# A change to a kernel

A Trainium2 kernel in raw Bass. Each change is traced through the code before it is run; then its result is given, and at the end why.

## The inputs

From the reference program:

~~~python
kernel_name = 'mk_adaln_ffn_d1_seqx_r2_9873a9'
~~~

The reference program's inputs, by name, type and shape:

~~~text
x: float32 [8, 512, 2048]
itok_B_3_7: int32 [8]
L0_cond_A: float32 [8, 2048, 16]
L0_cond_B: float32 [8, 16, 2048]
L0_ffn_weight: float32 [2048, 2048]
L0_ffn_bias: float32 [2048]
L0_ffn_gate_w: float32 [8, 2048]
L0_ffn_in_channel_scale: float32 [8, 2048]
L0_ffn_out_channel_scale: float32 [8, 2048]
~~~

## The kernel

This version passes the check below. Parts that the changes do not touch are left out, as marked.

~~~python
from contextlib import ExitStack
import concourse.bass as bass
from concourse import mybir
P = 128
F32 = mybir.dt.float32
F16 = mybir.dt.float16
BF16 = mybir.dt.bfloat16
I32 = mybir.dt.int32
ALU = mybir.AluOpType
ACT = mybir.ActivationFunctionType
AX = mybir.AxisListType
def adaln_ffn(nc, x, ids, lora_a, lora_b, weight, bias, gate_w, ics, ocs, out):
    NB, S, H = x.shape
    NA, O, R = lora_a.shape
    E = gate_w.shape[0]
    C = H // P
    T = S // P
    QW = 512
    Q = O // QW
    CQ = C // Q
    RE = R * E
    BW = R + E
    CT = 32
    PARTS = 3
    K2 = PARTS * PARTS * E
    UN = Q * T
    WT = O // P
    HALF = C // 2
    OSB = 4
    XTB = 4
    assert CQ * CT == P and BW <= CT and XTB == CQ
    assert RE == P and NA * R == P and H == O and Q * CQ == C and CQ == T == 4 and NB == 8
    x_v = x.rearrange("b (t p) h -> b p t h", p=P)
    out_v = out.rearrange("b (t p) h -> b p t h", p=P)
    a_v = lora_a.rearrange("a (p c) r -> p a (c r)", c=C)
    w_v = weight.rearrange("(w p) h -> w p h", p=P)
    gate_v = gate_w.rearrange("e (p c) -> p e c", c=C)
    ics_v = ics.rearrange("e (p c) -> p e c", c=C)
    with ExitStack() as ctx:
        def sb(name, shape, dt):
            return ctx.enter_context(nc.sbuf_tensor(name, shape, dt))
        def ps(name, shape, dt):
            return ctx.enter_context(nc.psum_tensor(name, shape, dt))
        def sem(name):
            return ctx.enter_context(nc.semaphore(name))
        wt = sb("sign_w_T", [P, C, O], F16)
# ... lines 47 to 59 left out
        pT = sb("p_T", [P, 2, T, P], F32)
        rT = sb("r_T", [K2, 2, T, P], BF16)
        scaled = sb("scaled", [P, OSB, QW], F32)
        sgn = scaled[:].rearrange("p n q -> p (n q)")[:, 0:H].bitcast(F16).rearrange("p (n h) -> p n h", n=2)
        brows = m
# ... lines 65 to 76 left out
        unow = sb("unscale_now", [P, 2], F32)
# ... lines 78 to 88 left out
        mx = sb("logit_max", [P, T], F32)
        ex = sb("exps", [P, T, E], F32)
        sm = sb("exp_sum", [P, T], F32)
        rs = sb("exp_sum_inv", [P, T], F32)
        rt = sb("routing", [P, T, E], F32)
        rd = sb("routing_rest", [P, T, E], F32)
        rparts = sb("routing_parts", [P, T, PARTS, PARTS, E], BF16)
        pn = sb("p_rows", [P, T, R, E], F32)
        ofull = pT[:, 0, 0, :]
        op16 = [pT[:, 0, 1 + i, 0:P // 2].bitcast(BF16) for i in range(PARTS)]
        accs = pn[:].rearrange("p t r e -> p (t r e)")
        fold = sb("tile_fold", [P, BW], F32)
        psM = ps("ps_m", [P, 2, QW], F32)
        psT = ps("ps_x_T", [P, 2, QW], F32)
        psPre = ps("ps_pre", [P, 2, QW], F32)
        psOs = ps("ps_oscale", [P, QW], F32)
        psP = ps("ps_p_T", [P, T, P], F32)
        psA = psP[:].rearrange("p t n -> p (t n)")
        psB = [psM[:, 0], psM[:, 1], psT[:, 0], psT[:, 1]]
        acc = psA[:, 0:T * BW].rearrange("p (t w) -> p t w", t=T)
        psR = psT[:, 0, 0:QW // 2].bitcast(BF16).rearrange("p (t n) -> p t n", t=T)
        psR0 = psOs[:, 0:QW // 2].bitcast(BF16).rearrange("p (t n) -> p t n", t=T)
        psW = [psPre[:, 0].bitcast(F16).rearrange("p (c n) -> p c n", c=HALF),
               psOs[:].bitcast(F16).rearrange("p (c n) -> p c n", c=HALF)]
        ids_in = sem("ids_in")
        number_ok = sem("number_ok")
        sort_step = sem("sort_step")
        order_ok = sem("order_ok")
# ... lines 117 to 146 left out
        bc_ok = sem("bc_ok")
# ... lines 148 to 159 left out
        m_done = sem("m_done")
        m_ok = sem("m_ok")
# ... lines 162 to 168 left out
        pre_done = sem("pre_done")
        os_done = sem("os_done")
        oscale_ok = sem("oscale_ok")
        mul_done = sem("mul_done")
        xbias_ok = sem("xbias_ok")
        out_ok = sem("out_ok")
        pool_out_ok = sem("pool_out_ok")
        block = ctx.enter_context(nc.Block())
        FIRST = {1: 5, 2: 7, 3: 8, 4: 10, 5: 11, 6: 12, 7: 14, 11: 16, 12: 17, 13: 18, 14: 19}
        SECOND = {0: 4, 1: 6, 3: 9, 6: 13, 7: 15}
        assert sorted([*FIRST.values(), *SECOND.values()]) == list(range(CQ, C + CQ))
        GROUP = {1: 0, 3: 1, 6: 2, 8: 3}
        FOLD = 8
        TAKE = FOLD + 1
        PTR = UN - 1
        GSLOT = {1: 0, 3: 1, 5: 2, 7: 3}
        SOFT = {FOLD: ([], ["max"]), FOLD + 1: (["shift"], []), FOLD + 2: (["sum"], ["inverse", "routing"]),
                FOLD + 3: (["rows", "part 0"], ["rest 0", "part 1"]), FOLD + 4: (["rest 1", "part 2"], [])}
        SOFTMAX_OPS = [op for s in sorted(SOFT) for ops in SOFT[s] for op in ops]
        X_LOAD = {4: 0, 5: 1, 8: 2, 12: 3}
        EVAC = {4: [0, 1], 5: [2, 3], 6: [4, 5], **{w: [w - 1] for w in range(7, WT)}}
        SPLIT = {1: 0, 2: 1, 4: 2, 5: 3, **{8 + n: Q + n for n in range(Q)}}
        M_PARTS = {12: [8, 9], 13: [10], 14: [11], 15: []}
        POOL_T = 2
        def dve_tiles(s):
            return sum(i % T != POOL_T for i in range(s + 1))
        def unit(table, s, ahead, ahead2):
            u = table.get(s)
            return None if u is None or not (ahead if u < C else ahead2) else u
        class Step:
            def __init__(self, j, par):
                self.j, self.par = j, par
            def at(self, per, c):
                if isinstance(self.j, int):
                    return per * (2 * self.j + self.par) + c
                return self.j * (2 * per) + (per * self.par + c)
            def half(self, per, c):
                return self.j * per + c
        def steps(eng, body):
            with eng.Fori(0, NB // 2 - 1) as j:
                body(Step(j, 0), True, True)
                body(Step(j, 1), True, True)
            body(Step(NB // 2 - 1, 0), True, False)
            body(Step(NB // 2 - 1, 1), False, False)
        @block.sync
        def _(sp):
            def entry(dram, k):
                at = order[0:1, k:k + 1] if isinstance(k, int) else order[0:1, bass.ds(k, 1)]
                b = sp.value_load(at, min_val=0, max_val=NB - 1)
                return dram[bass.ds(b, 1)].rearrange("b p t h -> (b p) t h")
            def load_x(src, par, q):
                sp.dma_start(xb[:, par, :, q * QW:(q + 1) * QW],
                             src[:, :, q * QW:(q + 1) * QW]).then_inc(x_in[par][q], 16)
            sp.dma_start(idrow[:], ids.rearrange("(a b) -> a b", a=1)).then_inc(ids_in, 16)
            for w in range(WT):
                if w == 1:
                    sp.dma_start(icss[:], ics_v).then_inc(ics_in, 16)
                    sp.dma_start(acol[:].rearrange("p a c r -> p a (c r)"), a_v).then_inc(a_in, 16)
                    sp.dma_start(gate[:], gate_v).then_inc(gate_in, 16)
                    sp.dma_start(brows[:], lora_b.rearrange("a r i -> (a r) i")).then_inc(b_in, 16)
                if w == 2:
                    sp.wait_ge(order_ok, 3)
# ... lines 231 to 249 left out
            def last_block(k, here, q):
                for t in range(T):
                    if q == Q - 1 or t == T - 1:
                        sp.wait_ge(out_ok, k.at(UN, OSB + dve_tiles(T * q + t)))
                        if t >= POOL_T:
                            sp.wait_ge(pool_out_ok, q + 1)
                    if q == Q - 1:
                        sp.dma_start(here[:, t:t + 1, q * QW:(q + 1) * QW],
                                     xb[:, k.par, t:t + 1, q * QW:(q + 1) * QW]).then_inc(stored[k.par][q], 16)
                if q < Q - 1:
                    sp.dma_start(here[:, :, q * QW:(q + 1) * QW],
                                 xb[:, k.par, :, q * QW:(q + 1) * QW]).then_inc(stored[k.par][q], 16)
            def body(k, ahead, ahead2):
                here = entry(out_v, k.at(1, 0))
                after = entry(x_v, k.at(1, 2)) if ahead2 else None
                for q in range(Q):
                    if not ahead:
                        last_block(k, here, q)
                        continue
                    sp.wait_ge(out_ok, k.at(UN, OSB + T * (q + 1)))
                    sp.dma_start(here[:, :, q * QW:(q + 1) * QW],
                                 xb[:, k.par, :, q * QW:(q + 1) * QW]).then_inc(stored[k.par][q], 16)
                    if ahead2:
                        sp.wait_ge(stored[k.par][q], k.half(16, 16))
                        load_x(after, k.par, q)
# ... lines 275 to 280 left out
        def _(pool):
            nc.gpsimd.memset(ident[:], 0.0).then_inc(ident_ok, 1)
            pool.wait_ge(ident_ok, 1)
            nc.gpsimd.affine_select(out=ident[:], in_=ident[:], compare_op=ALU.not_equal, fill=1.0, base=0,
                                    pattern=[[-1, P]], channel_multiplier=1).then_inc(ident_ok, 1)
            pool.wait_ge(ident_ok, 2)
            nc.gpsimd.tensor_copy(ident16[:], ident[:]).then_inc(ident_ok, 1)
            nc.gpsimd.tensor_copy(identb[:], ident[:]).then_inc(ident_ok, 1)
            nc.gpsimd.iota(number[:], pattern=[[1, NB]], base=0, channel_multiplier=0).then_inc(number_ok, 1)
            nc.gpsimd.memset(bcur[:], 0.0).then_inc(bcur_zero, 1)
            for jj in range(CQ):
                sl = slice(jj * CT, jj * CT + BW)
                if jj == 0:
                    nc.gpsimd.tensor_copy(fold[:], ident[:, sl]).then_inc(fold_ok, 1)
                else:
                    pool.wait_ge(fold_ok, jj)
                    nc.gpsimd.tensor_tensor(fold[:], fold[:], ident[:, sl], ALU.add).then_inc(fold_ok, 1)
            pool.wait_ge(gate_in, 16)
            pool.wait_ge(bcur_zero, 1)
            nc.gpsimd.tensor_copy(bcur[:, 0, :, 0:E], gate[:].rearrange("p e c -> p c e")).then_inc(gcols_ok, 1)
            pool.wait_ge(max_ok, 2)
            nc.gpsimd.partition_all_reduce(allmax[:], absmax[:], P, bass.bass_isa.ReduceOp.max).then_inc(allmax_ok, 1)
            pool.wait_ge(scale_ok, 1)
            nc.gpsimd.tensor_tensor(icss[:], icss[:], upscale[:, NA:NA + 1].unsqueeze(2).broadcast_to([P, E, C]),
                                    ALU.mult).then_inc(ics_scaled, 1)
            pool.wait_ge(ics_scaled, 1)
            def adapter_of(k):
                at = adapter[0:1, k:k + 1] if isinstance(k, int) else adapter[0:1, bass.ds(k, 1)]
                return pool.value_load(at, min_val=0, max_val=NA - 1)
            def scale_for(a, count, before):
                if before is not None:
                    pool.wait_ge(gfull_ok, before)
                nc.gpsimd.tensor_tensor(icsb[:], icss[:].rearrange("p e c -> p (e c)"),
                                        upscale[:, bass.ds(a, 1)].broadcast_to([P, E * C]), ALU.mult).then_inc(icsb_ok, 1)
                pool.wait_ge(icsb_ok, count)
            def g_full(a, grp):
                cols = acol[:, bass.ds(a, 1)].rearrange("p a c r -> p (a c) r")[:, grp * CQ:(grp + 1) * CQ, :]
                nc.gpsimd.tensor_tensor(gtmp[:, grp % 2].rearrange("p c (r e) -> p c r e", e=E),
                                        cols.unsqueeze(3).broadcast_to([P, CQ, R, E]),
                                        icsb[:].rearrange("p (e c) -> p c e", e=E)[:, grp * CQ:(grp + 1) * CQ]
                                        .unsqueeze(2).broadcast_to([P, CQ, R, E]), ALU.mult).then_inc(gfull_ok, 1)
            def take_weights(a, par):
                nc.gpsimd.tensor_copy(bcur[:, par, :, 0:BW],
                                      bc[:, :, bass.ds(a, 1), :].rearrange("p c a w -> p c (a w)")).then_inc(bcur_ok, 1)
                nc.gpsimd.tensor_copy(unow[:, par:par + 1], unscale[:, bass.ds(a, 1)]).then_inc(bcur_ok, 1)
            pool.wait_ge(order_ok, 3)
            a01 = [adapter_of(0), adapter_of(1)]
            for b in range(2):
                for grp in range(Q):
                    if grp == 0:
                        scale_for(a01[b], b + 1, Q * b if b else None)
                    if 4 * b + grp >= 2:
                        pool.wait_ge(glow_ok, 4 * b + grp - 1)
                    g_full(a01[b], grp)
                    if 4 * b + grp == 1:
                        pool.wait_ge(bc_ok, 2)
                        take_weights(a01[0], 0)
                        take_weights(a01[1], 1)
            pool.wait_ge(bias_in, 16)
            def body(k, ahead, ahead2):
                if ahead2:
                    a = adapter_of(k.at(1, 2))
                for s in range(UN):
                    q, t = divmod(s, T)
                    if s == 0:
                        pool.wait_ge(xtr_done, k.at(UN, UN))
                    xs = xb[:, k.par, t, q * QW:(q + 1) * QW]
                    nc.gpsimd.tensor_tensor(xs, xs, biasb[:, q * QW:(q + 1) * QW], ALU.add).then_inc(xbias_ok, 1)
                    if ahead2 and s == TAKE:
                        pool.wait_ge(oscale_ok, k.at(UN, 2))
                        take_weights(a, k.par)
                    if ahead2 and s in GSLOT:
                        grp = GSLOT[s]
                        pool.wait_ge(glow_ok, k.at(Q, 2 * Q + grp - 1))
                        if grp == 0:
                            scale_for(a, k.at(1, 3), k.at(Q, 2 * Q))
                        g_full(a, grp)
                if not ahead:
                    pool.wait_ge(xbias_ok, k.at(UN, UN))
                    for q in range(Q):
                        s = T * q + POOL_T
                        pool.wait_ge(mul_done, k.at(UN, s + 3))
                        xs = xb[:, k.par, POOL_T, q * QW:(q + 1) * QW]
                        nc.gpsimd.tensor_tensor(xs, xs, scaled[:, s % OSB], ALU.add).then_inc(pool_out_ok, 1)
            steps(pool, body)
        @block.scalar
        def _(act):
            def g_high(par, grp):
                nc.scalar.activation(g[:, par, 0, grp * CQ:(grp + 1) * CQ, :], gtmp[:, grp % 2], ACT.Copy).then_inc(ghigh_ok, 1)
            def evac_x(u, tr, free):
                act.wait_ge(xtr_done, tr)
                if free is not None:
                    act.wait_ge(bx_done, free)
                nc.scalar.activation(xT[:, u % XTB], psT[:, u % 2, :].rearrange("p (t n) -> p t n", t=T), ACT.Copy).then_inc(xT_ok, 1)
            def evac_m(par, q):
                return nc.scalar.activation(m[:, q * QW:(q + 1) * QW], psM[:, q % 2, :], ACT.Copy, scale=unow[:, par:par + 1])
            def exps(count):
                act.wait_ge(exp_in, count)
                nc.scalar.activation(ex[:], ex[:], ACT.Exp).then_inc(exp_ok, 1)
            def evac_acc(count):
                act.wait_ge(bx_done, count)
                nc.scalar.activation(accs, psA, ACT.Copy).then_inc(acc_ok, 1)
            def evac_pr(par, count, psR=psR):
                act.wait_ge(pr_done, count)
                nc.scalar.activation(pT[:, par], psP[:], ACT.Copy).then_inc(pT_ok, 1)
                nc.scalar.activation(rT[:, par], psR[0:K2], ACT.Copy).then_inc(rT_ok, 1)
            for w in range(WT):
                act.wait_ge(w_in[w % 4], 16 * (w // 4 + 1))
                if w >= 2:
                    act.wait_ge(wtr_done, 2 * (w - 1))
                nc.scalar.activation(sgn[:, w % 2, :], xb[:, 1, w % 4, :], ACT.Sign).then_inc(sign_ok, 1)
                for u in EVAC.get(w, []):
                    evac_x(u, u + 1, u // CQ if u >= XTB else None)
                if w in SPLIT:
                    n = SPLIT[w]
                    act.wait_ge(gfull_ok, n + 1)
                    g_high(n // Q, n % Q)
                if w >= 8 and w % 4 == 0:
                    if w == 8:
                        act.wait_ge(btr_done, Q)
                        act.wait_ge(bcur_ok, 4)
                    q = w // 4 - 2
                    act.wait_ge(m_done, q + 1)
                    evac_m(0, q).then_inc(m_ok, 1)
            evac_x(C - 1, C, Q - 1)
            evac_acc(Q)
            act.wait_ge(m_done, Q - 1)
            evac_m(0, Q - 2).then_inc(m_ok, 1)
            exps(1)
            evac_x(C, C + 1, Q)
            evac_x(C + 1, C + 2, Q)
            act.wait_ge(m_done, Q)
            evac_m(0, Q - 1).then_inc(m_ok, 1)
            nc.scalar.activation(scaled[0:1, 0, 0:1], ident[0:1, 0:1], ACT.Copy).then_inc(oscale_ok, 1)
            act.wait_ge(ostack_in, 16 * K2 // E)
            evac_pr(0, 1, psR0)
            for u in (C + 2, C + 3):
                evac_x(u, u + 1, Q)
            def body(k, ahead, ahead2):
                if ahead:
                    k1 = k.at(1, 1)
                    at = isnew[0:1, k1:k1 + 1] if isinstance(k1, int) else isnew[0:1, bass.ds(k1, 1)]
                    new = act.value_load(at, min_val=0, max_val=1)
                for s in range(UN):
                    q, t = divmod(s, T)
                    if ahead and s == FOLD:
                        evac_acc(k.at(Q, 2 * Q))
                    if ahead and s == FOLD + 2:
                        exps(k.at(1, 2))
                    u = unit(FIRST, s, ahead, ahead2)
                    if u is not None:
                        evac_x(u, k.at(C, C + u + 1), k.at(Q, Q + u // CQ))
                    if ahead and s == PTR:
                        evac_pr(1 - k.par, k.at(1, 2))
                    act.wait_ge(os_done, k.at(UN, s + 1))
                    if ahead or s < OSB:
                        act.wait_ge(out_ok, k.at(UN, s + 1))
                    elif t == POOL_T:
                        act.wait_ge(pool_out_ok, q)
                    else:
                        act.wait_ge(out_ok, k.at(UN, OSB + dve_tiles(s - OSB)))
                    nc.scalar.activation(scaled[:, s % OSB, :], psOs[:], ACT.Copy).then_inc(oscale_ok, 1)
                    u = unit(SECOND, s, ahead, ahead2)
                    if u is not None:
                        evac_x(u, k.at(C, C + u + 1), k.at(Q, Q + u // CQ))
                    if ahead2 and s - 1 in GSLOT:
                        grp = GSLOT[s - 1]
                        act.wait_ge(gfull_ok, k.at(Q, 2 * Q + grp + 1))
                        g_high(k.par, grp)
                    if ahead:
                        if q >= 1 and t == 0 or s == UN - 1:
                            with act.If(new == 1):
                                act.wait_ge(pre_done, k.at(UN, s + 1))
                                for qq in ([q - 1] if t == 0 else [Q - 1]):
                                    evac_m(1 - k.par, qq)
            act.wait_ge(order_ok, 3)
            steps(act, body)
        @block.vector
        def _(dve):
            V = nc.vector
            def sort_entries():
                steps_done = [0]
                def link(i):
                    steps_done[0] += 1
                    i.then_inc(sort_step, 1)
                    dve.wait_ge(sort_step, steps_done[0])
                def along(a):
                    return a.unsqueeze(1).broadcast_to([1, NB, NB])
                def across(a):
                    return a.unsqueeze(2).broadcast_to([1, NB, NB])
                dve.wait_ge(number_ok, 1)
                dve.wait_ge(ids_in, 16)
                V.tensor_copy(idf[:], idrow[:])
                link(V.tensor_copy(numberf[:], number[:]))
# ... lines 475 to 486 left out
            def split_oscale():
                dve.wait_ge(ocs_in, 16)
                V.tensor_copy(op16[0], ofull).then_inc(opart_ok, 1)
                dve.wait_ge(opart_ok, 1)
                V.tensor_tensor(ofull, ofull, op16[0], ALU.subtract).then_inc(osplit, 1)
                dve.wait_ge(osplit, 1)
                V.tensor_copy(op16[1], ofull).then_inc(opart_ok, 1)
                dve.wait_ge(opart_ok, 2)
                V.tensor_tensor(op16[2], ofull, op16[1], ALU.subtract).then_inc(opart_ok, 1)
            def evac_w(w):
                for half in range(2):
                    dve.wait_ge(wtr_done, 2 * w + half + 1)
                    V.tensor_copy(wt[:, half * HALF:(half + 1) * HALF, w * P:(w + 1) * P], psW[half]).then_inc(wt_ok, 1)
            def g_low(par, grp, count):
                dve.wait_ge(ghigh_ok, count)
                sl = slice(grp * CQ, (grp + 1) * CQ)
                V.tensor_tensor(g[:, par, 1, sl, :], gtmp[:, grp % 2], g[:, par, 0, sl, :], ALU.subtract).then_inc(glow_ok, 1)
            sort_entries()
            evac_w(0)
            dve.wait_ge(ics_in, 16)
            V.tensor_reduce(absmax[:, NA:NA + 1], icss[:].rearrange("p e c -> p (e c)"), AX.X, ALU.max,
                            apply_absolute_value=True).then_inc(max_ok, 1)
            dve.wait_ge(a_in, 16)
            V.tensor_reduce(absmax[:, 0:NA], acol[:].rearrange("p a c r -> p a (c r)"), AX.X, ALU.max,
                            apply_absolute_value=True).then_inc(max_ok, 1)
            V.tensor_copy(achunks.rearrange("p c (a r) -> p a c r", a=NA), acol[:]).then_inc(achunks_ok, 1)
            dve.wait_ge(ident_ok, 4)
            V.tensor_reduce(diag[:], ident[:].rearrange("p (a r) -> p a r", r=R), AX.X, ALU.add).then_inc(prep, 1)
            dve.wait_ge(allmax_ok, 1)
            V.tensor_scalar(allmax[:], allmax[:], 2.0 ** -100, None, ALU.max).then_inc(prep, 1)
            dve.wait_ge(prep, 2)
            V.tensor_scalar(pow2[:].bitcast(I32), allmax[:].bitcast(I32), 0x7F800000, None,
                            ALU.bitwise_and).then_inc(prep, 1)
            dve.wait_ge(prep, 3)
            V.reciprocal(upscale[:], pow2[:]).then_inc(prep, 1)
            V.tensor_scalar(unscale[:], pow2[:, 0:NA], pow2[:, NA:NA + 1], 2.0 ** -13, ALU.mult, ALU.mult).then_inc(prep, 1)
            dve.wait_ge(prep, 4)
            V.tensor_scalar(upscale[:, 0:NA], upscale[:, 0:NA], 2.0 ** 7, None, ALU.mult).then_inc(prep, 1)
            V.tensor_scalar(upscale[:, NA:NA + 1], upscale[:, NA:NA + 1], 2.0 ** 6, None, ALU.mult).then_inc(scale_ok, 1)
            dve.wait_ge(gtiles_done, 1)
            V.tensor_copy(accs[:, 0:P], psA[:, 0:P]).then_inc(gtiles_ok, 1)
            for n in range(Q):
                dve.wait_ge(btr_done, n + 1)
                V.tensor_copy(bc[:, n * CQ:(n + 1) * CQ, :, 0:R],
                              psB[n].rearrange("p (c a r) -> p c a r", c=CQ, a=NA)).then_inc(bt_ok, 1)
            evac_w(1)
            dve.wait_ge(ga_done, 1)
            V.tensor_copy(ga[:], psP[:, 0, 0:E]).then_inc(prep, 1)
            dve.wait_ge(prep, 7)
            V.tensor_tensor(rw[:], ga[:].unsqueeze(1).broadcast_to([P, NA, E]),
                            diag[:].unsqueeze(2).broadcast_to([P, NA, E]), ALU.mult).then_inc(rw_ok, 1)
            g_low(0, 0, 1)
            for n in range(2):
                dve.wait_ge(bcmm_done, n + 1)
                V.tensor_copy(bc[:, n * HALF:(n + 1) * HALF, :, R:BW],
                              psM[:, n, :].rearrange("p (c a e) -> p c a e", c=HALF, a=NA)).then_inc(bc_ok, 1)
            evac_w(2)
            g_low(0, 1, 2)
            CH = 8
            def softmax(b, op):
                def after(c):
                    dve.wait_ge(chain, b(CH, c))
                logits, bx = acc[:, :, R:BW], acc[:, :, 0:R]
                def parts(i, src):
                    return V.tensor_copy(rparts[:, :, i], src[:].unsqueeze(2).broadcast_to([P, T, PARTS, E]))
                if op == "max":
                    dve.wait_ge(fold_done, b(1, 1))
                    V.tensor_reduce(mx[:], logits, AX.X, ALU.max).then_inc(chain, 1)
                if op == "shift":
                    after(1)
                    V.tensor_tensor(ex[:], logits, mx[:].unsqueeze(2).broadcast_to([P, T, E]),
                                    ALU.subtract).then_inc(exp_in, 1)
                if op == "sum":
                    dve.wait_ge(exp_ok, b(1, 1))
                    V.tensor_reduce(sm[:], ex[:], AX.X, ALU.add).then_inc(chain, 1)
                if op == "inverse":
                    after(2)
                    V.reciprocal(rs[:], sm[:]).then_inc(chain, 1)
                if op == "routing":
                    after(3)
                    V.tensor_tensor(rt[:], ex[:], rs[:].unsqueeze(2).broadcast_to([P, T, E]),
                                    ALU.mult).then_inc(chain, 1)
                if op == "rows":
                    after(4)
                    V.tensor_tensor(pn[:], bx.unsqueeze(3).broadcast_to([P, T, R, E]),
                                    rt[:].unsqueeze(2).broadcast_to([P, T, R, E]), ALU.mult).then_inc(rp_ok, 1)
                if op == "part 0":
                    parts(0, rt).then_inc(chain, 1)
                if op == "rest 0":
                    after(5)
                    V.tensor_tensor(rd[:], rt[:], rparts[:, :, 0, 0, :], ALU.subtract).then_inc(chain, 1)
                if op == "part 1":
                    after(6)
                    parts(1, rd).then_inc(chain, 1)
                if op == "rest 1":
                    after(7)
                    V.tensor_tensor(rd[:], rd[:], rparts[:, :, 1, 0, :], ALU.subtract).then_inc(chain, 1)
                if op == "part 2":
                    after(8)
                    parts(2, rd).then_inc(rp_ok, 1)
# ... lines 587 to 593 left out
            fixed = lambda per, c: c
            for op in SOFTMAX_OPS:
                softmax(fixed, op)
            def body(k, ahead, ahead2):
                nxt = lambda per, c: k.at(per, per + c)
                def add_tile(s):
                    q, t = divmod(s, T)
                    if not ahead and t == POOL_T:
                        return
                    dve.wait_ge(mul_done, k.at(UN, s + 3))
                    dve.wait_ge(xbias_ok, k.at(UN, s + 1))
                    xs = xb[:, k.par, t, q * QW:(q + 1) * QW]
                    V.tensor_tensor(xs, xs, scaled[:, s % OSB], ALU.add).then_inc(out_ok, 1)
                for s in range(UN):
                    q, t = divmod(s, T)
                    first, second = SOFT.get(s, ([], [])) if ahead else ([], [])
                    dve.wait_ge(pre_done, k.at(UN, s + 1))
                    dve.wait_ge(oscale_ok, k.at(UN, s + 2))
                    V.tensor_tensor(scaled[:, s % OSB], psPre[:, s % 2], scaled[:, s % OSB], ALU.mult).then_inc(mul_done, 1)
                    for op in first:
                        softmax(nxt, op)
                    if s >= 1:
                        add_tile(s - 1)
                    if ahead2 and s - 2 in GSLOT:
                        grp = GSLOT[s - 2]
                        g_low(k.par, grp, k.at(Q, 2 * Q + grp + 1))
                    for op in second:
                        softmax(nxt, op)
                add_tile(UN - 1)
            V.memset(mx[:, 0:1], 0.0).then_inc(out_ok, OSB)
            V.memset(mx[:, 1:2], 0.0).then_inc(mul_done, 2)
            steps(dve, body)
        @block.tensor
        def _(pe):
            mm = nc.tensor.matmul
            def transpose_x(u, par, loaded, free):
                if loaded is not None:
                    pe.wait_ge(x_in[par][u // CQ], loaded)
                if free is not None:
                    pe.wait_ge(xT_ok, free)
                for t in range(T):
                    i = nc.tensor.transpose(psT[:, u % 2, t * P:(t + 1) * P], xb[:, par, t, u * P:(u + 1) * P],
                                            ident[:])
                i.then_inc(xtr_done, 1)
            def product_x(grp, par, ready):
                pe.wait_ge(xT_ok, ready)
                for jj in range(CQ):
                    i = mm(psA[jj * CT:(jj + 1) * CT, :], bcur[:, par, grp * CQ + jj, :],
                           xT[:, jj].rearrange("p t n -> p (t n)"), start=(grp == 0), stop=(grp == Q - 1))
                i.then_inc(bx_done, 1)
            def fold_tiles(ready):
                pe.wait_ge(acc_ok, ready)
                for t in range(T):
                    i = mm(acc[:, t, :], accs[:, t * P:(t + 1) * P], fold[:], start=True, stop=True)
                i.then_inc(fold_done, 1)
            def product_m(q, t, par, free=None, tell=False):
                if t == 0 and free is not None:
                    pe.wait_ge(m_ok, free)
                for c in range(t * CQ, (t + 1) * CQ):
                    for part in range(2):
                        i = mm(psM[:, q % 2, :], g[:, par, part, c, :], wt[:, c, q * QW:(q + 1) * QW],
                               start=(c == 0 and part == 0), stop=(c == C - 1 and part == 1))
                if t == T - 1 and tell:
                    i.then_inc(m_done, 1)
            def transpose_pr(ready, free, psR=psR):
                pe.wait_ge(rp_ok, ready)
                if free is not None:
                    pe.wait_ge(xT_ok, free)
                for t in range(T):
                    nc.tensor.transpose(psP[:, t, :], pn[:, t].rearrange("p r e -> p (r e)"), ident[:])
                for t in range(T):
                    i = nc.tensor.transpose(psR[0:K2, t, :], rparts[:, t].rearrange("p i j e -> p (i j e)"), identb[:])
                i.then_inc(pr_done, 1)
            def transpose_w(w):
                pe.wait_ge(sign_ok, w + 1)
                for half in range(2):
                    if w >= 1:
                        pe.wait_ge(wt_ok, 2 * (w - 1) + half + 1)
                    for c in range(HALF):
                        i = nc.tensor.transpose(psW[half][:, c, :],
                                                sgn[:, w % 2, half * HALF + c:H:C], ident16[:])
                    i.then_inc(wtr_done, 1)
# ... lines 676 to 687 left out
                if c % CQ == CQ - 1:
                    i.then_inc(btr_done, 1)
            transpose_w(1)
            pe.wait_ge(gtiles_ok, 1)
            pe.wait_ge(fold_ok, CQ)
            mm(psA[:, 0:E], accs[:, 0:P], fold[:, 0:E], start=True, stop=True).then_inc(ga_done, 1)
            pe.wait_ge(rw_ok, 1)
            pe.wait_ge(bt_ok, Q)
            for c in range(C):
                i = mm(psM[:, c // HALF, (c % HALF) * NA * E:(c % HALF + 1) * NA * E], brows[:, c * P:(c + 1) * P],
                       rw[:].rearrange("p a e -> p (a e)"), start=True, stop=True)
                if c % HALF == HALF - 1:
                    i.then_inc(bcmm_done, 1)
            transpose_w(2)
            transpose_w(3)
            transpose_x(0, 0, 16, None)
            transpose_x(1, 0, None, None)
            def transpose_x0(u):
                transpose_x(u, 0, 16 if u % CQ == 0 else None, u - 1)
            def transpose_x1(u):
                transpose_x(u, 1, 16 if u == 0 else None, C + u - 1)
            for w in range(4, WT + 4):
# ... lines 710 to 712 left out
                    transpose_w(w)
                for n in M_PARTS.get(w, [w - 4]):
                    q, t = divmod(n, T)
                    if t == 0:
                        pe.wait_ge(wt_ok, 2 * T * (q + 1))
                        if q == 0:
                            pe.wait_ge(bc_ok, 2)
                    if q == 0:
                        pe.wait_ge(glow_ok, t + 1)
                    product_m(q, t, 0, q - 1 if q >= 2 else None, tell=True)
                if w == 5:
                    pe.wait_ge(bcur_ok, 2)
                    product_x(0, 0, CQ)
                if w in (2 * CQ, 3 * CQ, C - 1):
                    grp = Q - 1 if w == C - 1 else w // CQ - 1
                    product_x(grp, 0, CQ * (grp + 1))
                for u in {4: [2, 3], 5: [4, 5], 6: [6]}.get(w, []):
                    transpose_x0(u)
                if w == WT + 2:
                    transpose_x1(0)
                    transpose_x1(1)
                if w == WT:
                    fold_tiles(1)
            transpose_pr(2, None, psR0)
            transpose_x1(2)
            transpose_x1(3)
            pe.wait_ge(m_ok, Q)
            pe.wait_ge(order_ok, 3)
            pe.wait_ge(ostack_in, 16 * K2 // E)
            def body(k, ahead, ahead2):
                def slots(make_m):
                    for s in range(UN):
                        q, t = divmod(s, T)
                        sl = slice(q * QW, (q + 1) * QW)
                        def transpose(table):
                            u = unit(table, s, ahead, ahead2)
                            if u is None:
                                return
                            if u < C:
                                loaded = k.half(16, 16 + 16 * k.par) if u % CQ == 0 else None
                                transpose_x(u, 1 - k.par, loaded, k.at(C, C + u - 1))
                            else:
                                loaded = k.half(16, 32) if u == C else None
                                transpose_x(u - C, k.par, loaded, k.at(C, C + u - 1))
                        if ahead and s in GROUP:
                            if GROUP[s] == 0:
                                pe.wait_ge(bcur_ok, k.at(2, 4))
                            product_x(GROUP[s], 1 - k.par, k.at(C, C + CQ * (GROUP[s] + 1)))
                        transpose(FIRST)
                        if ahead and s == PTR:
                            transpose_pr(k.at(2, 4), k.at(C, 2 * C + CQ - 1) if ahead2 else None)
                        if make_m and s == UN - 1:
                            product_m(q, t, 1 - k.par)
                        if s == 0:
                            pe.wait_ge(pT_ok, k.at(1, 1))
                            pe.wait_ge(rT_ok, k.at(1, 1))
                        pe.wait_ge(oscale_ok, k.at(UN, s + 1))
                        mm(psOs[:], rT[:, k.par, t, :], oparts[:, sl], start=True, stop=True).then_inc(os_done, 1)
                        pe.wait_ge(mul_done, k.at(UN, s + 1))
                        mm(psPre[:, s % 2], pT[:, k.par, t, :], m[:, sl], start=True, stop=True).then_inc(pre_done, 1)
                        transpose(SECOND)
                        if make_m and s < UN - 1:
                            if s == 0:
                                pe.wait_ge(glow_ok, k.at(Q, 2 * Q))
                            product_m(q, t, 1 - k.par)
                        if ahead and s == FOLD:
                            fold_tiles(k.at(1, 2))
                if ahead:
                    k1 = k.at(1, 1)
                    at = isnew[0:1, k1:k1 + 1] if isinstance(k1, int) else isnew[0:1, bass.ds(k1, 1)]
                    new = pe.value_load(at, min_val=0, max_val=1)
                    with pe.If(new == 1):
                        slots(True)
                    with pe.Else():
                        slots(False)
                else:
                    slots(False)
            steps(pe, body)
_INS = ['x', 'itok_B_3_7', 'L0_cond_A', 'L0_cond_B', 'L0_ffn_weight', 'L0_ffn_bias', 'L0_ffn_gate_w',
        'L0_ffn_in_channel_scale', 'L0_ffn_out_channel_scale']
def kernel(**inputs):
# ... lines 794 to 799 left out
    for name in _INS:
        a = _np.ascontiguousarray(inputs[name])
        arrays[f"in_{name}_dram"] = a
        args.append(nc.dram_tensor(f"in_{name}_dram", a.shape, _mybir.dt.from_np(a.dtype), kind="ExternalInput").ap())
    shape = inputs['x'].shape
    args.append(nc.dram_tensor("out_0_dram", shape, _mybir.dt.float32, kind="ExternalOutput").ap())
# ... lines 806 to 809 left out
~~~

## The check

Each version is built for the chip and then run in the instruction-level simulator with its race detector on. The run must end, and the outputs must be finite and agree with the reference within bounds. A version can fail by a data race, a semaphore race, a deadlock, NaN or inf, wrong values, a read of memory that it has not written, or a refusal by the build. The simulator fills memory that was never written with NaN and refuses most reads of bytes that still belong to an earlier tile.

## Change 1, to the kernel above

~~~diff
--- before.py
+++ after.py
@@ -27,6 +27,7 @@
     WT = O // P
     HALF = C // 2
     OSB = 4
+    NPRE = 3
     XTB = 4
     assert CQ * CT == P and BW <= CT and XTB == CQ
     assert RE == P and NA * R == P and H == O and Q * CQ == C and CQ == T == 4 and NB == 8
@@ -98,13 +99,14 @@
         op16 = [pT[:, 0, 1 + i, 0:P // 2].bitcast(BF16) for i in range(PARTS)]
         accs = pn[:].rearrange("p t r e -> p (t r e)")
         fold = sb("tile_fold", [P, BW], F32)
-        psM = ps("ps_m", [P, 2, QW], F32)
+        psM = ps("ps_m", [P, QW], F32)
         psT = ps("ps_x_T", [P, 2, QW], F32)
-        psPre = ps("ps_pre", [P, 2, QW], F32)
+        psPre = ps("ps_pre", [P, NPRE, QW], F32)
         psOs = ps("ps_oscale", [P, QW], F32)
         psP = ps("ps_p_T", [P, T, P], F32)
         psA = psP[:].rearrange("p t n -> p (t n)")
-        psB = [psM[:, 0], psM[:, 1], psT[:, 0], psT[:, 1]]
+        psM2 = [psM[:], psPre[:, NPRE - 1]]
+        psB = [*psM2, psT[:, 0], psT[:, 1]]
         acc = psA[:, 0:T * BW].rearrange("p (t w) -> p t w", t=T)
         psR = psT[:, 0, 0:QW // 2].bitcast(BF16).rearrange("p (t n) -> p t n", t=T)
         psR0 = psOs[:, 0:QW // 2].bitcast(BF16).rearrange("p (t n) -> p t n", t=T)
@@ -190,6 +192,9 @@
         SPLIT = {1: 0, 2: 1, 4: 2, 5: 3, **{8 + n: Q + n for n in range(Q)}}
         M_PARTS = {12: [8, 9], 13: [10], 14: [11], 15: []}
         POOL_T = 2
+        def bank(k, s):
+            return (s + k.par) % NPRE
+        M_CHUNKS = {1: range(0, 5), 2: range(5, 10), 3: range(10, C)}
         def dve_tiles(s):
             return sum(i % T != POOL_T for i in range(s + 1))
         def unit(table, s, ahead, ahead2):
@@ -359,7 +364,7 @@
                     pool.wait_ge(xbias_ok, k.at(UN, UN))
                     for q in range(Q):
                         s = T * q + POOL_T
-                        pool.wait_ge(mul_done, k.at(UN, s + 3))
+                        pool.wait_ge(mul_done, k.at(UN, s + OSB + 1))
                         xs = xb[:, k.par, POOL_T, q * QW:(q + 1) * QW]
                         nc.gpsimd.tensor_tensor(xs, xs, scaled[:, s % OSB], ALU.add).then_inc(pool_out_ok, 1)
             steps(pool, body)
@@ -372,8 +377,8 @@
                 if free is not None:
                     act.wait_ge(bx_done, free)
                 nc.scalar.activation(xT[:, u % XTB], psT[:, u % 2, :].rearrange("p (t n) -> p t n", t=T), ACT.Copy).then_inc(xT_ok, 1)
-            def evac_m(par, q):
-                return nc.scalar.activation(m[:, q * QW:(q + 1) * QW], psM[:, q % 2, :], ACT.Copy, scale=unow[:, par:par + 1])
+            def evac_m(par, q, src=psM[:]):
+                return nc.scalar.activation(m[:, q * QW:(q + 1) * QW], src, ACT.Copy, scale=unow[:, par:par + 1])
             def exps(count):
                 act.wait_ge(exp_in, count)
                 nc.scalar.activation(ex[:], ex[:], ACT.Exp).then_inc(exp_ok, 1)
@@ -401,16 +406,16 @@
                         act.wait_ge(bcur_ok, 4)
                     q = w // 4 - 2
                     act.wait_ge(m_done, q + 1)
-                    evac_m(0, q).then_inc(m_ok, 1)
+                    evac_m(0, q, psM2[q % 2]).then_inc(m_ok, 1)
             evac_x(C - 1, C, Q - 1)
             evac_acc(Q)
             act.wait_ge(m_done, Q - 1)
-            evac_m(0, Q - 2).then_inc(m_ok, 1)
+            evac_m(0, Q - 2, psM2[(Q - 2) % 2]).then_inc(m_ok, 1)
             exps(1)
             evac_x(C, C + 1, Q)
             evac_x(C + 1, C + 2, Q)
             act.wait_ge(m_done, Q)
-            evac_m(0, Q - 1).then_inc(m_ok, 1)
+            evac_m(0, Q - 1, psM2[(Q - 1) % 2]).then_inc(m_ok, 1)
             nc.scalar.activation(scaled[0:1, 0, 0:1], ident[0:1, 0:1], ACT.Copy).then_inc(oscale_ok, 1)
             act.wait_ge(ostack_in, 16 * K2 // E)
             evac_pr(0, 1, psR0)
@@ -433,12 +438,10 @@
                     if ahead and s == PTR:
                         evac_pr(1 - k.par, k.at(1, 2))
                     act.wait_ge(os_done, k.at(UN, s + 1))
-                    if ahead or s < OSB:
-                        act.wait_ge(out_ok, k.at(UN, s + 1))
-                    elif t == POOL_T:
+                    if not ahead and s >= OSB and t == POOL_T:
                         act.wait_ge(pool_out_ok, q)
                     else:
-                        act.wait_ge(out_ok, k.at(UN, OSB + dve_tiles(s - OSB)))
+                        act.wait_ge(mul_done, k.at(UN, s + 1))
                     nc.scalar.activation(scaled[:, s % OSB, :], psOs[:], ACT.Copy).then_inc(oscale_ok, 1)
                     u = unit(SECOND, s, ahead, ahead2)
                     if u is not None:
@@ -539,7 +542,7 @@
             for n in range(2):
                 dve.wait_ge(bcmm_done, n + 1)
                 V.tensor_copy(bc[:, n * HALF:(n + 1) * HALF, :, R:BW],
-                              psM[:, n, :].rearrange("p (c a e) -> p c a e", c=HALF, a=NA)).then_inc(bc_ok, 1)
+                              psM2[n].rearrange("p (c a e) -> p c a e", c=HALF, a=NA)).then_inc(bc_ok, 1)
             evac_w(2)
             g_low(0, 1, 2)
             CH = 8
@@ -600,16 +603,18 @@
                     q, t = divmod(s, T)
                     if not ahead and t == POOL_T:
                         return
-                    dve.wait_ge(mul_done, k.at(UN, s + 3))
+                    dve.wait_ge(mul_done, k.at(UN, s + OSB + 1))
                     dve.wait_ge(xbias_ok, k.at(UN, s + 1))
                     xs = xb[:, k.par, t, q * QW:(q + 1) * QW]
-                    V.tensor_tensor(xs, xs, scaled[:, s % OSB], ALU.add).then_inc(out_ok, 1)
+                    V.tensor_tensor(xs, psPre[:, bank(k, s)], xs, ALU.add).then_inc(out_ok, 1)
                 for s in range(UN):
                     q, t = divmod(s, T)
                     first, second = SOFT.get(s, ([], [])) if ahead else ([], [])
                     dve.wait_ge(pre_done, k.at(UN, s + 1))
                     dve.wait_ge(oscale_ok, k.at(UN, s + 2))
-                    V.tensor_tensor(scaled[:, s % OSB], psPre[:, s % 2], scaled[:, s % OSB], ALU.mult).then_inc(mul_done, 1)
+                    pre, by = psPre[:, bank(k, s)], scaled[:, s % OSB]
+                    to = by if not ahead and t == POOL_T else pre
+                    V.tensor_tensor(to, pre, by, ALU.mult).then_inc(mul_done, 1)
                     for op in first:
                         softmax(nxt, op)
                     if s >= 1:
@@ -621,7 +626,7 @@
                         softmax(nxt, op)
                 add_tile(UN - 1)
             V.memset(mx[:, 0:1], 0.0).then_inc(out_ok, OSB)
-            V.memset(mx[:, 1:2], 0.0).then_inc(mul_done, 2)
+            V.memset(mx[:, 1:2], 0.0).then_inc(mul_done, OSB)
             steps(dve, body)
         @block.tensor
         def _(pe):
@@ -646,15 +651,12 @@
                 for t in range(T):
                     i = mm(acc[:, t, :], accs[:, t * P:(t + 1) * P], fold[:], start=True, stop=True)
                 i.then_inc(fold_done, 1)
-            def product_m(q, t, par, free=None, tell=False):
-                if t == 0 and free is not None:
-                    pe.wait_ge(m_ok, free)
-                for c in range(t * CQ, (t + 1) * CQ):
+            def product_m(q, chunks, par, to=psM[:]):
+                for c in chunks:
                     for part in range(2):
-                        i = mm(psM[:, q % 2, :], g[:, par, part, c, :], wt[:, c, q * QW:(q + 1) * QW],
+                        i = mm(to, g[:, par, part, c, :], wt[:, c, q * QW:(q + 1) * QW],
                                start=(c == 0 and part == 0), stop=(c == C - 1 and part == 1))
-                if t == T - 1 and tell:
-                    i.then_inc(m_done, 1)
+                return i
             def transpose_pr(ready, free, psR=psR):
                 pe.wait_ge(rp_ok, ready)
                 if free is not None:
@@ -694,7 +696,7 @@
             pe.wait_ge(rw_ok, 1)
             pe.wait_ge(bt_ok, Q)
             for c in range(C):
-                i = mm(psM[:, c // HALF, (c % HALF) * NA * E:(c % HALF + 1) * NA * E], brows[:, c * P:(c + 1) * P],
+                i = mm(psM2[c // HALF][:, (c % HALF) * NA * E:(c % HALF + 1) * NA * E], brows[:, c * P:(c + 1) * P],
                        rw[:].rearrange("p a e -> p (a e)"), start=True, stop=True)
                 if c % HALF == HALF - 1:
                     i.then_inc(bcmm_done, 1)
@@ -719,7 +721,11 @@
                             pe.wait_ge(bc_ok, 2)
                     if q == 0:
                         pe.wait_ge(glow_ok, t + 1)
-                    product_m(q, t, 0, q - 1 if q >= 2 else None, tell=True)
+                    if t == 0 and q >= 2:
+                        pe.wait_ge(m_ok, q - 1)
+                    i = product_m(q, range(t * CQ, (t + 1) * CQ), 0, psM2[q % 2])
+                    if t == T - 1:
+                        i.then_inc(m_done, 1)
                 if w == 5:
                     pe.wait_ge(bcur_ok, 2)
                     product_x(0, 0, CQ)
@@ -740,6 +746,14 @@
             pe.wait_ge(order_ok, 3)
             pe.wait_ge(ostack_in, 16 * K2 // E)
             def body(k, ahead, ahead2):
+                def wait_pre(s):
+                    u = s - NPRE + (k.par == 0 and s < 2)
+                    if ahead or u < 0:
+                        pe.wait_ge(out_ok, k.at(UN, OSB + u + 1))
+                    elif u % T == POOL_T:
+                        pe.wait_ge(mul_done, k.at(UN, OSB + u + 1))
+                    else:
+                        pe.wait_ge(out_ok, k.at(UN, OSB + dve_tiles(u)))
                 def slots(make_m):
                     for s in range(UN):
                         q, t = divmod(s, T)
@@ -762,19 +776,21 @@
                         if ahead and s == PTR:
                             transpose_pr(k.at(2, 4), k.at(C, 2 * C + CQ - 1) if ahead2 else None)
                         if make_m and s == UN - 1:
-                            product_m(q, t, 1 - k.par)
+                            product_m(q, M_CHUNKS[t], 1 - k.par)
                         if s == 0:
                             pe.wait_ge(pT_ok, k.at(1, 1))
                             pe.wait_ge(rT_ok, k.at(1, 1))
                         pe.wait_ge(oscale_ok, k.at(UN, s + 1))
                         mm(psOs[:], rT[:, k.par, t, :], oparts[:, sl], start=True, stop=True).then_inc(os_done, 1)
-                        pe.wait_ge(mul_done, k.at(UN, s + 1))
-                        mm(psPre[:, s % 2], pT[:, k.par, t, :], m[:, sl], start=True, stop=True).then_inc(pre_done, 1)
+                        wait_pre(s)
+                        mm(psPre[:, bank(k, s)], pT[:, k.par, t, :], m[:, sl], start=True, stop=True).then_inc(pre_done, 1)
                         transpose(SECOND)
-                        if make_m and s < UN - 1:
-                            if s == 0:
+                        if make_m and t >= 1 and s < UN - 1:
+                            if s == 1:
                                 pe.wait_ge(glow_ok, k.at(Q, 2 * Q))
-                            product_m(q, t, 1 - k.par)
+                            if t == 1:
+                                pe.wait_ge(oscale_ok, k.at(UN, s + 2))
+                            product_m(q, M_CHUNKS[t], 1 - k.par)
                         if ahead and s == FOLD:
                             fold_tiles(k.at(1, 2))
                 if ahead:
~~~

### Trace

1. The hunks in the diff's order:
 - `NPRE = 3` is added.
 - `psM` goes from two banks to one and `psPre` from two to three. `psM2` pairs `psM` with `psPre[:, 2]`, and `psB` uses that pair.
 - `bank(k, s)` and `M_CHUNKS` are new.
 - Pool's last-entry wait on `mul_done` becomes `s + OSB + 1`.
 - `evac_m` takes a source, and the prologue calls pass `psM2[...]`.
 - ACT's wait before writing `scaled` moves from `out_ok` to `mul_done`.
 - DVE reads the `bc` columns from `psM2[n]`.
 - DVE multiplies in place in `psPre`, and the add reads `psPre`. Only the Pool tiles of the last entry still go to `scaled`.
 - The seed of `mul_done` goes from 2 to `OSB`.
 - `product_m` loses its internal wait and increment, which the prologue now does itself.
 - `wait_pre` replaces PE's `mul_done` wait. In the body `product_m` runs at t = 1, 2, 3 only, with an `oscale_ok` wait at t = 1.

2. PSUM space: `psM` 1, `psT` 2, `psPre` 3, `psOs` 1, `psP` 1 make 8 banks of 2 KiB. The Trainium skill's PSUM page gives 8 per partition, so the total fits exactly. All dtypes are fp32.

3. Are the new operands legal? The multiply has inputs `psPre` (PSUM) and `scaled` (SBUF) and output fp32 `psPre`. The add has inputs `psPre` and `xs` and output `xs` in SBUF. The PSUM page allows VectorE one PSUM tensor input and 4-byte writes, and both instructions comply. Pool's last-entry add still reads only `scaled` and `xb`, because `to = by if not ahead and t == POOL_T`.

4. Prologue aliasing. `psPre[:, 2]` now holds a block of `psB`, the second half of the `bc` products, and m quarters 1 and 3. `psW[0]` is `psPre[:, 0]`, a different bank. The products into `psM2` wait `bt_ok` Q, so the `psB` copies have finished. Quarter 0 waits `bc_ok` 2, and quarter 1 follows it on PE. Quarter 2 waits `m_ok` 1 and quarter 3 waits `m_ok` 2, now written as `if t == 0 and q >= 2`. `m_done` is still raised on each quarter's last matmul, at t == T - 1. Each `evac_m` passes q % 2: q = 0 `psM`, 1 `psPre[:, 2]`, 2 `psM`, 3 `psPre[:, 2]`. Before the body PE waits `m_ok` Q, so bank 2 is free at slot 2. Bank 0 is free because quarter 3 waited `wt_ok` 32. Some prologue lines, including part of PE's, are left out; every printed use of `psM` fits the new shape.

5. Bank rotation inside an entry. `bank` is (s + par) % 3, so slot s follows slot s - 3. For s = 6 in an entry with `ahead`, u = 3 and the wait is `out_ok` ≥ 16k + 8. The seed is 4 and each unit adds one, so unit 3 brings the count to 4 + 16k + 4 = 16k + 8. That is the add which last reads the bank.

6. Does the rotation break at an entry seam, since 16 % 3 = 1? From par 0 to par 1, units 13, 14, 15 held banks 1, 2, 0, and slots 0, 1, 2 of par 1 take 1, 2, 0; u = -3, -2, -1 matches. From par 1 to par 0, units 13, 14, 15 held banks 2, 0, 1, while slots 0, 1, 2 take 0, 1, 2. Bank 0's last user is unit 14 and bank 1's is unit 15. The term `(k.par == 0 and s < 2)` gives u = -2 and -1, naming 14 and 15. Slot 2 has u = -1, later than the unit 13 it needs. For the first entry these waits ask 3, 4 and 4, met by the seed of 4.

7. Last entry. Negative u uses the previous entry, where all 16 adds counted. For u = 2, `mul_done` ≥ 16k + 7 is exactly unit 2's multiply, the only reader of that bank because Pool takes the result from `scaled`. For u = 3, `out_ok` ≥ 16k + 4 + `dve_tiles(3)` = 16k + 7, which is the third DVE add, tile 3. Both are right.

8. `mul_done` arithmetic. Unit s ends at 4 + 16k + s + 1, and DVE's and Pool's add waits ask k.at(UN, s + 5), the same number. DVE's read of its own PSUM result therefore has an explicit wait; by the VectorE page, DVE's own DRAIN does not make a same-engine read after write safe.

9. Can ACT overwrite `scaled` too early now that it no longer waits for adds? At slot s it asks 16k + s + 1, the multiply of unit s - 4, the last reader of that slot in ordinary tiles. In the last entry the Pool slots s = 6, 10, 14 wait `pool_out_ok` 1, 2, 3, which are the Pool adds of units 2, 6, 10. Slot 2 there overwrites unit 14 of the previous entry, which was an ordinary tile. The old `sgn` alias is finished with: `os_done` comes after PE's transposes.

10. Single bank `psM`. Quarter q is summed at s = 4q + 1, 4q + 2, 4q + 3 over chunks 0–4, 5–9, 10–15. That is all 16, with start at c = 0 and stop at c = 15. At s = 4q + 4 ACT waits `pre_done` ≥ 16k + s + 1, whose matmul is issued after the sum. The TensorE page says matmuls complete in program order. For s = 15 the product precedes the pre matmul, and ACT waits for unit 15.

11. Could PE start the next quarter before `evac_m` has read `psM`? At s = 5 PE waits `oscale_ok` ≥ 16k + 7. The prologue gives 1, so unit 5 ends at 16k + 7. ACT issues that copy in slot 5, after slot 4's `evac_m`, and ACT is strict FIFO. That copy's completion stands for the earlier one, as the reads of `m` in the next entry already need. Quarter 3, evacuated in slot 15, is covered by slot 1 of the next entry.

12. Is `m` overwritten while it is read? Chunk q - 1 is written after unit 4q's pre matmul, past all units of that quarter. Chunk 3 is written after unit 15. Reads of chunk 0 in the next entry wait for unit 15's copy, which follows slot 4's evacuation.

13. Does the new PE wait close a cycle? At s = 1 PE waits for ACT's unit 1 copy. Ahead of it in ACT sit `evac_x(4)`, needing product group 0, and `evac_x(5)`; PE has issued both at the head of slot 1. At s = 5 ACT's slot 4 needs `gfull_ok` for group 1, hence DVE's `g_low` for group 0 in its slot 3, which needs `pre_done` of unit 3 only. At s = 9 ACT needs `bx_done` of group 3 (PE slot 8) and group 3 of `g`, which rests on DVE slot 7. At s = 13 ACT has passed `exps`, fed by DVE slot 9. None waits for a later PE instruction.

14. Does `wait_pre` close one? PE slot s needs add s - 3, done in DVE slot s - 2, whose multiply needs pre s - 2. At the seam, slot 1 of par 0 needs unit 15's add, the last in DVE's entry, which needs PE's finished slot 15, Pool's `xbias_ok` and ACT's unit 15 copy, for which PE has already waited in slot 0.

15. Moving the `glow_ok` wait from slot 0 to slot 1 still puts it before the first product that reads `g`. In the Else branch neither product nor evacuation runs, so the dropped wait has nothing to guard.

16. The riskiest new access is PE writing `psPre` at the par 1 to par 0 seam, closed by `u = s - NPRE + (k.par == 0 and s < 2)`. Second is the reuse of the one `psM` bank, closed by `pe.wait_ge(oscale_ok, k.at(UN, s + 2))`. No fault was found, and the arithmetic order (multiply, then add to x plus bias) is unchanged. The forecast is that the version passes, with the residual risk in the omitted lines and in how the race detector treats ACT's queue order.

Verdict before the run: it passes the check (chance of passing: 88 in 100).

### Result

The version passed the check. It also gave the right result on a Trainium2 chip.

## Why change 1 passed

A near version failed with a data race:

~~~text
PsumBankConflict: PSUM bank conflict (core 0): PE WRITE(ps_pre) and the earlier DVE WRITE(ps_pre) both use PSUM bank 3, partitions 0-31, and nothing orders them: the earlier instruction is DVE instruction #133 and engine PE is only synchronized with DVE instructions through #132.
Prior Instruction I-1945 : DVE TensorTensor wait:S[oscale_ok]>=R[DVE_tmp_1930] out=[dt.float32@ps_pre_set:[[1536, 128], [1, 512]]] in=[dt.float32@ps_pre_set:[[1536, 128], [1, 512]], dt.float32@scaled_set+1536:[[2048, 128], [1, 512]]] op=AluOpType.mult  update:S[mul_done]++1
[cut]
~~~

From that version to this one:

~~~diff
--- before.py
+++ after.py
@@ -193,4 +193,6 @@
         M_PARTS = {12: [8, 9], 13: [10], 14: [11], 15: []}
         POOL_T = 2
+        def bank(k, s):
+            return (s + k.par) % NPRE
         M_CHUNKS = {1: range(0, 5), 2: range(5, 10), 3: range(10, C)}
         def dve_tiles(s):
@@ -605,5 +607,5 @@
                     dve.wait_ge(xbias_ok, k.at(UN, s + 1))
                     xs = xb[:, k.par, t, q * QW:(q + 1) * QW]
-                    V.tensor_tensor(xs, psPre[:, s % NPRE], xs, ALU.add).then_inc(out_ok, 1)
+                    V.tensor_tensor(xs, psPre[:, bank(k, s)], xs, ALU.add).then_inc(out_ok, 1)
                 for s in range(UN):
                     q, t = divmod(s, T)
@@ -611,5 +613,5 @@
                     dve.wait_ge(pre_done, k.at(UN, s + 1))
                     dve.wait_ge(oscale_ok, k.at(UN, s + 2))
-                    pre, by = psPre[:, s % NPRE], scaled[:, s % OSB]
+                    pre, by = psPre[:, bank(k, s)], scaled[:, s % OSB]
                     to = by if not ahead and t == POOL_T else pre
                     V.tensor_tensor(to, pre, by, ALU.mult).then_inc(mul_done, 1)
@@ -746,5 +748,5 @@
             def body(k, ahead, ahead2):
                 def wait_pre(s):
-                    u = s - NPRE
+                    u = s - NPRE + (k.par == 0 and s < 2)
                     if ahead or u < 0:
                         pe.wait_ge(out_ok, k.at(UN, OSB + u + 1))
@@ -782,5 +784,5 @@
                         mm(psOs[:], rT[:, k.par, t, :], oparts[:, sl], start=True, stop=True).then_inc(os_done, 1)
                         wait_pre(s)
-                        mm(psPre[:, s % NPRE], pT[:, k.par, t, :], m[:, sl], start=True, stop=True).then_inc(pre_done, 1)
+                        mm(psPre[:, bank(k, s)], pT[:, k.par, t, :], m[:, sl], start=True, stop=True).then_inc(pre_done, 1)
                         transpose(SECOND)
                         if make_m and t >= 1 and s < UN - 1:
~~~

The weakest place is the entry seam. There are 16 units and three `psPre` banks, so 16 % 3 = 1 and the rotation slips by one per entry. Two lines hold it: `return (s + k.par) % NPRE` and `u = s - NPRE + (k.par == 0 and s < 2)`.

From par 0 to par 1, units 13, 14, 15 hold banks 1, 2, 0, and slots 0, 1, 2 take 1, 2, 0 with u = -3, -2, -1. From par 1 to par 0, units 14 and 15 hold banks 0 and 1; slots 0 and 1 take those banks with u = -2 and -1.

The near version used `s % NPRE` and `u = s - NPRE`. Unit 15 held bank 0, the next slot 0 took bank 0 again, but PE waited only for unit 13's add. The message fits. With one bank of `psM` and two of `psT` ahead, PSUM bank 3 is likely `psPre[:, 0]`. `scaled_set+1536` is slot 3, as 15 % 4 = 3, so #133 is likely unit 15's multiply. Instruction #132 is then likely unit 13's add, which DVE issues just before it.

The rule comes from the message, and the PSUM page agrees: two engines in one bank and quadrant must be ordered.

The trace in hindsight. The forecast was right. Step 6 decided it, tracing both seams unit by unit.

Step 13 is false in two places, harmlessly. "hence DVE's `g_low` for group 0": Pool's group 1 waits `glow_ok` ≥ k.at(Q, 2 * Q + 0), which the previous work's group 3 already meets. "group 3 of `g`, which rests on DVE slot 7": that wait is 2Q + 2, met by group 1's `g_low`, in DVE slot 5. Both needs come earlier than stated, so no cycle arises.

The run settles step 16's doubt about ACT's queue order and step 4's about left-out prologue lines: neither failed.

To carry over. When a rotation of PSUM banks has a length that does not divide the units per loop entry, list the last holder of each bank at every seam, and check that the wait before each first write names that holder or a later unit.
